# A change to a kernel

A Trainium2 kernel in raw Bass. Each change is traced through the code before it is run; then its result is given, and at the end why.

## The inputs

From the reference program:

~~~python
kernel_name = 'mk_flamingo_gated_d2_seqx_r8_19c38b'
~~~

The reference program's inputs, by name, type and shape:

~~~text
x: float32 [8, 128, 512]
ctx_4096: float32 [8, 128, 512]
mask_1x1xSxS2_ff0: float32 [1, 1, 128, 128]
g_xattn: float32 [2]
g_ffn: float32 [2]
L0_xattn_q_proj_w: float32 [4096, 512]
L0_xattn_k_proj_w: float32 [1024, 512]
L0_xattn_v_proj_w: float32 [1024, 512]
L0_xattn_o_proj_w: float32 [512, 4096]
L0_xattn_q_norm_w: float32 [128]
L0_xattn_k_norm_w: float32 [128]
L0_ffn_up: float32 [16, 32, 128]
L0_ffn_down: float32 [16, 128, 32]
L0_ffn_perm: int32 [512]
L1_xattn_Wt: float32 [128, 128]
L1_xattn_Wp: float32 [128, 128]
L1_xattn_Wg: float32 [128, 128]
L1_xattn_Wz: float32 [128, 16]
L1_xattn_gn_w: float32 [128]
L1_xattn_gn_b: float32 [128]
L1_ffn_gate_w: float32 [8, 512]
L1_ffn_gate_b: float32 [8]
L1_ffn_expert_w: float32 [8, 512, 512]
L1_ffn_expert_b: float32 [8, 512]
~~~

## The kernel

This version passes the check below. Parts that the changes do not touch are left out, as marked.

~~~python
from contextlib import ExitStack
import concourse.bass as bass
from concourse.bass import IndirectOffsetOnAxis
from concourse import mybir
F32 = mybir.dt.float32
F32R = mybir.dt.float32r
I32 = mybir.dt.int32
ALU = mybir.AluOpType
ACT = mybir.ActivationFunctionType
LN_EXP_SET = "natural_log_exp_and_others"
AX_X = mybir.AxisListType.X
P = 128
B = 8
HB = B // 2
D = 512
KT = D // P
T = B * P
HG = 4
G = 8
UNITS = G * B
# ... lines 21 to 32 left out
SLOTS = 6
# ... lines 34 to 36 left out
QTOK = 2 * P
HALVES = ((0, HB), (HB, B))
THIRDS = ((0, HB), (HB, HB + 2), (HB + 2, B))
# ... lines 40 to 46 left out
def newton_rsqrt(eng, sem, count, half, seed, tmp, out, three_halves):
# ... lines 48 to 51 left out
    eng.tensor_tensor(tmp, three_halves[:, 0:tmp.shape[1]], tmp, ALU.subtract).then_inc(sem, 1)
# ... lines 53 to 58 left out
def updates_with_stats(dve, s, update, updated, bn_done, mv_done, xval_done, groups):
    for lo, hi in groups:
        for i in range(lo, hi + 2):
            if i < hi:
                update(i).then_inc(updated, 1)
            if lo + 1 <= i <= hi:
                dve.wait_ge(updated, i)
                dve.bn_stats(s.bn[:, i - 1, :], s.x[:, i - 1, :]).then_inc(bn_done, 1)
            if i >= lo + 2:
                dve.wait_ge(bn_done, i - 1)
                dve.bn_aggr(s.mv[:, i - 2, :], s.bn[:, i - 2, :]).then_inc(mv_done, 1)
        layernorm_var(dve, s, mv_done, hi, slice(lo, hi)).then_inc(xval_done, 1)
# ... lines 71 to 73 left out
def layernorm_var(dve, s, step, count, cols):
    dve.wait_ge(step, count)
    return dve.tensor_scalar(s.xval[:, cols], s.mv[:, cols, 1], EPS, 0.5, ALU.add, ALU.mult)
# ... lines 77 to 81 left out
    def sem(self, name):
        self.sems.append(self.nc.alloc_semaphore(name))
        return self.sems[-1]
# ... lines 85 to 87 left out
def project_kv(nc, d, s):
    with ExitStack() as ctx:
# ... lines 90 to 135 left out
        kv_ps = s.ps[0:3]
        kT_ps = s.ps[3:5]
        xT_ps = s.ps[5:7]
# ... lines 139 to 144 left out
        def _(sp):
# ... lines 146 to 149 left out
            for dst, src in ((s.ident[:, :], d.ident), (qw[:, :], d.qw), (kw[:, :], d.kw),
# ... lines 151 to 154 left out
            for dst, src in ((s.up[:, :, :], d.up), (s.down[:, :], d.down), (s.perm_col[:, :], d.perm_col),
                             (s.wt[:, :], d.wt), (s.wzT[:, :], d.wzT), (s.wgT[:, :], d.wgT), (s.wpT[:, :], d.wpT),
                             (s.group_mean[:, :], d.group_mean), (s.gn_w[:, :], d.gn_w), (s.gn_b[:, :], d.gn_b)):
# ... lines 158 to 184 left out
        def _(act):
# ... lines 186 to 192 left out
            act.activation(s.tgates[:, :], s.gates[:, :], ACT.Tanh).then_inc(gates_ready, 1)
# ... lines 194 to 227 left out
        def _(pool):
            pool.memset(s.c15[:, :], 1.5).then_inc(s.c15_set, 1)
            pool.wait_ge(s.c15_set, 1)
            for i in range(NK):
                pool.wait_ge(sumsq_done, i + 1)
                reached(pool, rstd_done, i)
                pool.tensor_scalar(val[:, i % 2, :], ss[:, i % 2, :], 0.5 / P, 0.5 * EPS, ALU.mult, ALU.add)\
# ... lines 235 to 244 left out
        def _(dve):
            dve.memset(s.eps[:, :], EPS).then_inc(s.eps_set, 1)
            def split_w(w, kts):
                for kt in kts:
# ... lines 249 to 256 left out
                    dve.tensor_tensor(w_lo[:, w % 2, kt, :], w_raw[:, w % 2, kt, :],
                                      w_hi[:, w % 2, kt, :].bitcast(F32), ALU.subtract).then_inc(w_lo_done, 1)
            for kt in range(KT):
                split_w(0, [kt])
                dve.wait_ge(ctx_hi_done, kt + 1)
                dve.tensor_tensor(ctx_lo[:, kt, 0:HALF], ctx_raw[:, kt, 0:HALF], ctx_hi[:, kt, 0:HALF].bitcast(F32),
                                  ALU.subtract).then_inc(ctx_lo_done, 1)
            dve.wait_ge(small_ld, 16 * 5)
            dve.tensor_tensor(qkw[:, :], qw[:, :], kw[:, :], ALU.mult).then_inc(qkw_done, 1)
            for kt in range(KT):
                dve.wait_ge(ctx_hi_done, KT + kt + 1)
                dve.tensor_tensor(ctx_lo[:, kt, HALF:T], ctx_raw[:, kt, HALF:T], ctx_hi[:, kt, HALF:T].bitcast(F32),
                                  ALU.subtract).then_inc(ctx_lo_done, 1)
            dve.wait_ge(qkw_done, 1)
            for i in range(NU):
# ... lines 272 to 294 left out
                if i == HB + B:
                    dve.wait_ge(stats_step, 2 * B)
                    dve.tensor_scalar(xval[:, :], mv[:, :, 1], EPS, 0.5, ALU.add, ALU.mult).then_inc(xval_done, 1)
                if XT0 - 1 <= i < XT0 - 1 + B:
# ... lines 299 to 301 left out
                    dve.tensor_scalar(xln[:, n % 2, :], s.x[:, n, :], mv[:, n, 0:1], xrstd[:, n:n + 1],
                                      ALU.subtract, ALU.mult).then_inc(xln_done, 1)
                if XT0 <= i < XT0 + B:
                    n = i - XT0
                    dve.wait_ge(xT_hi_done, n + 1)
                    dve.tensor_tensor(s.xT_lo[:, :, n * P:(n + 1) * P], blocks(xT_ps[n % 2][:, :]),
                                      s.xT_hi[:, :, n * P:(n + 1) * P].bitcast(F32), ALU.subtract)\
                        .then_inc(xT_lo_done, 1)
        @block.tensor
        def _(pe):
            for i in range(NU):
# ... lines 313 to 318 left out
                tok = slice(b * P, (b + 1) * P)
                for kt in range(KT):
# ... lines 321 to 324 left out
                    hi, lo = w_hi[:, w % 2, kt, :], w_lo[:, w % 2, kt, :]
                    pe.matmul(kv_ps[i % 3][:, :], ctx_hi[:, kt, tok], hi, start=(kt == 0), stop=False)
                    pe.matmul(kv_ps[i % 3][:, :], ctx_lo[:, kt, tok], hi, start=False, stop=False)
                    last = pe.matmul(kv_ps[i % 3][:, :], ctx_hi[:, kt, tok], lo, start=False, stop=(kt == KT - 1))
                last.then_inc(kv_done, 1)
                if 2 <= i < NK + 2:
# ... lines 331 to 335 left out
                    for h in range(HG):
                        last = pe.transpose(kT_ps[n % 2][:, h * P:(h + 1) * P], k_sb[:, n % 2, h * P:(h + 1) * P],
                                            s.ident[:, :])
                    last.then_inc(kT_done, 1)
                if XT0 <= i < XT0 + B:
# ... lines 341 to 343 left out
                    for kt in range(KT):
                        last = pe.transpose(xT_ps[n % 2][:, kt * P:(kt + 1) * P], xln[:, n % 2, kt * P:(kt + 1) * P],
                                            s.ident[:, :])
# ... lines 347 to 349 left out
def attention(nc, d, s, block):
    with ExitStack() as ctx:
# ... lines 352 to 392 left out
        ss_done, same_done, picked_done = m.sem("ss_done"), m.sem("same_row_done"), m.sem("ss_picked")
        sumsq_done, ln_done, seed_done = m.sem("q_sumsq"), m.sem("q_ln"), m.sem("q_seeded")
        newton, rstd_done = m.sem("q_newton"), m.sem("q_rstd_done")
        half_done = m.sem("q_half_done")
        qT_copied = m.sem("qT_copied")
        s_done, masked, max_done = m.sem("s_done"), m.sem("masked"), m.sem("max_done")
        exp_done, rsum_done, p_done = m.sem("exp_done"), m.sem("rsum_done"), m.sem("p_done")
        pT_done, pT_hi_done, pT_lo_done = m.sem("pT_done"), m.sem("pT_hi_done"), m.sem("pT_lo_done")
# ... lines 401 to 406 stand in the diff
            return isinstance(g, int) and g == G - 1 and b == last
        q_ps, o_ps = s.ps[0:2], s.ps[2:4]
        ss_ps, s_ps, pT_ps, oT_ps = s.ps[4], s.ps[5], s.ps[6], s.ps[7]
        def run(eng, stages, last_stages):
            def step(g, odd, b):
                last = isinstance(g, int) and 8 * g + b >= UNITS - QAHEAD
                for stage, ahead in last_stages if last else stages:
                    u = 8 * g + b + ahead
                    if not isinstance(u, int) or 0 <= u < UNITS:
# ... lines 416 to 430 left out
        LN2_LAST = {HB - 1: slice(0, HB), HB + 1: slice(HB, HB + 2), B - 1: slice(HB + 2, B)}
        C45 = LN2_LAST[HB + 1]
        def unit_of(b):
            return b // HB, b % HB, slice(b // HB * HALF, (b // HB + 1) * HALF)
        @block.sync
        def _(sp):
# ... lines 437 to 479 left out
            sp.dma_start(s.ctx_nat[:, :, :], d.ctx).then_inc(s.ctx_nat_ld, 16)
        @block.scalar
        def _(act):
            act.wait_ge(qeps_set, 1)
            def oT_split(u, b, g, odd):
                act.wait_ge(pv_done, u + 1)
# ... lines 486 to 502 left out
            def pT_split(u, b, g, odd):
                act.wait_ge(pT_done, u + 1)
                reached(act, pv_done, u)
# ... lines 506 to 522 left out
            def v_split(u, b, g, odd):
                reached(act, v_ld[b // 4], 16 * g)
                reached(act, pv_done, u - 3)
# ... lines 526 to 563 left out
            def copy_z(*bs):
                for n in bs:
# ... lines 566 to 579 left out
        def _(pool):
            def v_split(u, b, g, odd):
                pool.wait_ge(v_hi_done, u + 1)
                pool.tensor_tensor(v_lo[:, b % 4, :], v_raw[:, b, :], v_hi[:, b % 4, :].bitcast(F32), ALU.subtract)\
# ... lines 584 to 588 left out
            def wq_split(kt):
                def stage(u, b, g, odd):
# ... lines 591 to 593 left out
                    pool.tensor_tensor(wq_lo[odd][:, kt, :], wq_raw[:, kt, :], wq_hi[odd][:, kt, :].bitcast(F32),
                                       ALU.subtract).then_inc(wq_lo_done, 1)
                return stage
            def wo_split(h):
                def stage(u, b, g, odd):
# ... lines 599 to 601 left out
                    pool.tensor_tensor(wo_lo[odd][:, h, :], wo_raw[:, h, :], wo_hi[odd][:, h, :].bitcast(F32),
                                       ALU.subtract).then_inc(wo_lo_done, 1)
# ... lines 604 to 614 left out
            def normalise_x(n):
                pool.tensor_scalar(xln2[:, n, :], s.x[:, n, :], mv[:, n, 0:1], s.xrstd[:, n:n + 1],
                                   ALU.subtract, ALU.mult).then_inc(xln_done[0], 1)
# ... lines 618 to 638 left out
        def _(dve):
# ... lines 640 to 643 left out
            dve.wait_ge(s.ones_set, 3)
            dve.tensor_copy(s.ones_r[:, :], s.ones[:, :]).then_inc(s.ones_set, 1)
            for k in range(EXTRA):
                dve.memset(s.steps[:, k:k + 1], float(P * (k + 1))).then_inc(s.ones_set, 1)
            dve.tensor_reduce(same[:, :], s.ident[:, :].rearrange("p (q t) -> p t q", t=ROWS), axis=AX_X, op=ALU.add)\
# ... lines 649 to 654 stand in the diff
                dve.tensor_tensor(oT_lo[:, :], oT_ps[:, :], oT_hi[:, :].bitcast(F32), ALU.subtract)\
                    .then_inc(oT_lo_done, 1)
            def mask_max(u, b, g, odd):
                c, bb, _ = unit_of(b)
                dve.wait_ge(s_done, u + 1)
# ... lines 660 to 662 left out
                for h in range(HG):
                    cols = slice(h * P, (h + 1) * P)
                    last = dve.scalar_tensor_tensor(out=p_sb[:, b % 2, cols], in0=s_ps[:, cols],
                                                    scalar=rstd[:, c, h * HB + bb:h * HB + bb + 1], in1=mask[:, :],
                                                    op0=ALU.mult, op1=ALU.add)
# ... lines 668 to 671 left out
            def pick_sums(u, b, g, odd):
# ... lines 673 to 678 left out
                dve.tensor_tensor(picked[:, :, :], blocks(ss_ps[:, :], HG * HB),
                                  same[:, :].unsqueeze(1).to_broadcast([P, HG * HB, ROWS]), ALU.mult).then_inc(picked_done, 1)
                dve.wait_ge(picked_done, half + 1)
                reached(dve, ln_done, half - 1)
                dve.tensor_reduce(ss[:, c, :], picked[:, :, :], axis=AX_X, op=ALU.add).then_inc(sumsq_done, 1)
            def q_half(u, b, g, odd):
# ... lines 685 to 689 left out
                dve.tensor_scalar(val[:, c, :], ss[:, c, :], 0.5, 0.5 * P * EPS, ALU.mult, ALU.add).then_inc(half_done, 1)
# ... lines 691 to 694 left out
            def pT_split(u, b, g, odd):
                dve.wait_ge(pT_hi_done, u + 1)
                dve.tensor_tensor(pT_lo[:, :], pT_ps[:, :], pT_hi[:, :].bitcast(F32), ALU.subtract)\
                    .then_inc(pT_lo_done, 1)
            def accumulate(u, b, g, odd):
                dve.wait_ge(o_done, u + 1)
                reached(dve, acc_done, u)
                dve.scalar_tensor_tensor(out=s.x[:, b, :], in0=o_ps[b % 2][:, :], scalar=s.tgates[:, 0:1],
                                         in1=s.x[:, b, :], op0=ALU.mult, op1=ALU.add).then_inc(acc_done, 1)
# ... lines 704 to 709 left out
            def split_bias(u, b, g, odd):
                if isinstance(g, int) and g == 0 and b == B - 1:
                    dve.wait_ge(s.exp_b_split, 1)
                    dve.tensor_tensor(s.exp_b_lo[:, :], s.exp_b[:, :], s.exp_b_hi[:, :].bitcast(F32), ALU.subtract)\
# ... lines 714 to 720 left out
            def normalise_ln2(u, b, g, odd):
                if after(u, b, g, HB - 1):
# ... lines 723 to 725 left out
                    for n in (2, 3):
                        dve.tensor_scalar(xln2[:, n, :], s.x[:, n, :], mv[:, n, 0:1], s.xrstd[:, n:n + 1],
                                          ALU.subtract, ALU.mult).then_inc(xln_done[1], 1)
            def normalise_ln2_45(u, b, g, odd):
                if after(u, b, g, HB + 1):
                    dve.wait_ge(xrstd_done, 2)
                    for n in (HB, HB + 1):
                        dve.tensor_scalar(xln2[:, n, :], s.x[:, n, :], mv[:, n, 0:1], s.xrstd[:, n:n + 1],
                                          ALU.subtract, ALU.mult).then_inc(xln_done[1], 1)
# ... lines 735 to 743 left out
        def _(pe):
# ... lines 745 to 754 left out
            def q_proj(u, b, g, odd):
# ... lines 756 to 758 left out
                head = slice(h * P, (h + 1) * P)
                for kt in range(KT):
                    if b == 0 and not (isinstance(g, int) and g == 0):
                        pe.wait_ge(wq_lo_done, 4 * g - 3 + kt)
                    hi, lo = wq_hi[odd][:, kt, head], wq_lo[odd][:, kt, head]
                    xh, xl = s.xT_hi[:, kt, toks], s.xT_lo[:, kt, toks]
                    pe.matmul(q_ps[b % 2][:, :], hi, xh, start=(kt == 0), stop=False)
                    pe.matmul(q_ps[b % 2][:, :], hi, xl, start=False, stop=False)
                    last = pe.matmul(q_ps[b % 2][:, :], lo, xh, start=False, stop=(kt == KT - 1))
                last.then_inc(q_done, 1)
            def sum_squares(u, b, g, odd):
# ... lines 770 to 773 left out
                reached(pe, picked_done, 2 * g + b // HG)
# ... lines 775 to 779 left out
            def p_transpose(u, b, g, odd):
                pe.wait_ge(p_done, u + 1)
                reached(pe, pT_lo_done, u)
                for h in range(HG):
                    last = pe.transpose(pT_ps[:, h * P:(h + 1) * P], p_sb[:, b % 2, h * P:(h + 1) * P],
                                        s.ident[:, :])
# ... lines 786 to 799 left out
            def values(u, b, g, odd):
# ... lines 801 to 807 left out
                pe.matmul(oT_ps[:, :], v_hi[:, b % 4, :], pT_lo[:, :], start=False, stop=True).then_inc(pv_done, 1)
            def transpose_x(u, b, g, odd):
                if after(u, b, g, HB - 1):
                    pe.wait_ge(s.z_copied[1], 1)
                    pe.wait_ge(squared, UNITS)
                    pe.wait_ge(qT_copied, UNITS)
                    pe.wait_ge(picked_done, UNITS // HG)
                    pe.wait_ge(masked, UNITS)
                    for n in range(HB):
                        pe.wait_ge(xln_done[n // 2], n % 2 + 1)
                        for kt in range(KT):
                            last = pe.transpose(xT_ps[n][:, kt * P:(kt + 1) * P], xln2[:, n, kt * P:(kt + 1) * P],
                                                s.ident[:, :])
                        last.then_inc(xT_done, 1)
            def transpose_x45(u, b, g, odd):
                if after(u, b, g, HB + 1):
                    pe.wait_ge(xT_copied[1], 3)
                    pe.wait_ge(xT_copied[0], 1)
                    for n in (HB, HB + 1):
                        pe.wait_ge(xln_done[1], n - 1)
                        for kt in range(KT):
                            last = pe.transpose(xT_ps[n - 2][:, kt * P:(kt + 1) * P], xln2[:, n, kt * P:(kt + 1) * P],
                                                s.ident[:, :])
# ... lines 831 to 833 left out
            def z01(u, b, g, odd):
                if after(u, b, g, B - 2):
                    pe.wait_ge(s.ctx_nat_ld, 16)
                    pe.wait_ge(squared, UNITS)
                    pe.wait_ge(qT_copied, UNITS)
# ... lines 839 to 854 left out
def middle(nc, d, s, block):
    with ExitStack() as ctx:
# ... lines 857 to 860 left out
        xT, yU, xg, yT = s.xT2, s.yU, s.xg, s.yT
# ... lines 862 to 864 left out
        dev = m.sb("dev", [P, B])
# ... lines 866 to 869 left out
        newton, xrstd_done = s.xnewton2, s.xrstd2_done
        xln_done, xT_done, xT_copied = s.xln2_done, s.xT2_done, s.xT2_copied
        ctx_nat_ld = s.ctx_nat_ld
        xT_stored = [m.sem(f"xT2_stored{c}") for c in range(3)]
        gathered = [m.sem(f"xg_gathered{n}") for n in range(3 * KT)]
# ... lines 875 to 881 stand in the diff
        dev_step, gvar_done, gvar_copied = m.sem("dev_step"), m.sem("gvar_done"), m.sem("gvar_copied")
        col_step = m.sem("col_step")
        y_done, x_done, xval3_done = m.sem("y_done"), m.sem("x2_done"), m.sem("xval3_done")
        bn_done, mv_done = m.sem("bn3_done"), m.sem("mv3_done")
        xln3_ln, xseed3_done, xrstd3_done = m.sem("xln3_ln"), m.sem("xseed3_done"), m.sem("xrstd3_done")
        newton4, negm_done = m.sem("newton_y"), m.sem("neg_mean3_done")
        newton3, xshift3_done, xln3_done = m.sem("newton3"), m.sem("xshift3_done"), m.sem("xln3_done")
# ... lines 889 to 891 left out
        res_done, ctx_scaled, centred = m.sem("res_done"), m.sem("ctx_scaled"), m.sem("centred")
        s.res_done, s.centred, s.row_done, s.p_done, s.att_done = res_done, centred, row_done, p_done, att_done
        s.g_copied3, s.yrstd_done, s.xln3_done = g_copied, yrstd_done, xln3_done
        xT_ps, z_ps = {6: s.ps[0], 7: s.ps[1]}, {4: s.ps[6], 5: s.ps[7], 6: s.ps[2], 7: s.ps[3]}
        up_ps = [s.pairs[i] for i in (3, 2, 1)]
        yT_ps, g_ps = s.ps[0:2], s.ps[6:8]
        y_ps, p_ps, sm_ps = [s.ps[i] for i in (0, 2, 3)], [s.ps[i] for i in (4, 5, 0, 2)], s.ps[1]
# ... lines 899 to 904 stand in the diff
            q, jt = divmod(k - KT, KT)
            return jt, slice(HALF + q * QTOK, HALF + (q + 1) * QTOK)
        def hidden(k, j):
            if k < KT:
                return hid[:, 4 * (k % 2) + 2 * j:4 * (k % 2) + 2 * j + 2, :]
            return hid[:, 2 * (k % 4):2 * (k % 4) + 2, :].rearrange("p a (c n) -> p (a c) n", n=QTOK)[:, 2 * j:2 * j + 2, :]
# ... lines 911 to 913 left out
        def _(sp):
            for pair in range(HB):
                c = (0, 0, 1, 2)[pair]
                by_act, by_dve = ((2, 0), (3, 1), (4, 2), (0, 4))[pair]
                reached(sp, xT_copied[1], by_act)
                reached(sp, xT_copied[0], by_dve)
                lo = THIRDS[c][0] * P
# ... lines 921 to 930 stand in the diff
            for e in (4, 5, 0, 1, 2, 3):
                sp.dma_start(s.exp_w[:, e, :, :], d.exp_w[e]).then_inc(s.exp_ld[e // 2], 16)
        @block.scalar
        def _(act):
            def copy_z(b):
# ... lines 936 to 944 left out
            def copy_g(b):
                act.wait_ge(g_done, b + 1)
                act.activation(s.g[:, b, :], g_ps[b % 2][:, :], ACT.Copy).then_inc(g_copied, 1)
            def seed3(c):
                cols = slice(*THIRDS[c])
                act.wait_ge(mv_done, THIRDS[c][1])
                reached(act, xrstd3_done, c)
# ... lines 952 to 960 stand in the diff
            act.preload_act_table(ACT.Gelu)
            for k in range(PACKS):
                toks = pack(k)[1]
                if k < 2:
                    act.wait_ge(xT_done, HB + 2 + 2 * k)
                reached(act, down_done, hidden_free(k))
                for j in range(2):
                    act.wait_ge(up_done, 4 * k + 2 * j + 2)
                    act.activation(hidden(k, j), up_ps[(2 * k + j) % 3][:, :, 0:toks.stop - toks.start], ACT.Gelu)\
# ... lines 970 to 992 stand in the diff
            act.activation(yseed[:, :], yln[:, :], ACT.Exp, scale=-0.5).then_inc(yseed_done, 1)
        @block.gpsimd
        def _(pool):
            def scale_ctx(bs):
                for b in bs:
                    pool.tensor_scalar(ctx_res[:, b, :], s.ctx_nat[:, b, :], s.tgates[:, 1:2], s.tb[:, 0:1],
                                       ALU.mult, ALU.add).then_inc(ctx_scaled, 1)
            def scatter(c, jt):
                lo, hi = THIRDS[c]
                pool.wait_ge(yT_copied, c * KT + jt + 1)
                pool.indirect_dma_start(out=d.yT_scr[c],
                                        out_offset=IndirectOffsetOnAxis(ap=s.perm_col[:, jt:jt + 1], axis=0),
                                        in_=yT[:, jt, lo * P:hi * P], in_offset=None).then_inc(scattered[c], 16)
            def rstd3(c):
                cols = slice(*THIRDS[c])
                pool.wait_ge(xseed3_done, c + 1)
                pool.wait_ge(xval3_done, c + 1)
# ... lines 1010 to 1013 left out
                pool.tensor_tensor(xshift[:, cols], negm[:, cols], xrstd[:, cols], ALU.mult).then_inc(xshift3_done, 1)
            def add_ctx(*bs):
                for b in bs:
                    pool.wait_ge(ctx_scaled, b + 1)
                    pool.wait_ge(x_done, b + 1)
                    pool.tensor_tensor(ctx_res[:, b, :], s.x[:, b, :], ctx_res[:, b, :], ALU.add).then_inc(res_done, 1)
            def gather(c):
                lo, hi = THIRDS[c]
                pool.wait_ge(xT_stored[c], 16 * (hi - lo) // 2)
                for jt in range(KT):
                    pool.indirect_dma_start(out=xg[:, jt, lo * P:hi * P], out_offset=None, in_=d.xT_scr[c],
# ... lines 1025 to 1039 stand in the diff
                scatter(1, jt)
            for jt in range(KT):
                scatter(2, jt)
            add_ctx(0, 1)
# ... lines 1044 to 1052 stand in the diff
                dve.wait_ge(z_done, b + 1)
                dve.tensor_copy(s.z[:, b, :], z_ps[b][:, :]).then_inc(z_copied[0], 1)
            def normalise2(b):
                dve.tensor_scalar(xln2[:, b, :], s.x[:, b, :], mv[:, b, 0:1], xrstd[:, b:b + 1],
                                  ALU.subtract, ALU.mult).then_inc(xln_done[1], 1)
            def copy_xT(b):
                dve.wait_ge(xT_done, b + 1)
                dve.tensor_copy(xT[:, :, b * P:(b + 1) * P], blocks(xT_ps[b][:, :])).then_inc(xT_copied[0], 1)
            def z_stats(b):
                dve.wait_ge(z_copied[0], 1) if b == B - 1 else dve.wait_ge(z_copied[1], b + 1)
# ... lines 1063 to 1070 stand in the diff
            dve.wait_ge(xrstd_done, 3)
            normalise2(6)
            normalise2(7)
            copy_z(7)
            copy_xT(6)
            copy_xT(7)
            z_stats(0)
            for k in range(PACKS):
                jt, toks = pack(k)
                dve.wait_ge(down_done, k + 1)
                dve.tensor_copy(yT[:, jt, toks], yT_ps[k % 2][:, 0:toks.stop - toks.start]).then_inc(yT_copied, 1)
                if k < B - 1:
                    z_stats(k + 1)
            def update_x(b):
                dve.wait_ge(y_done, b + 1)
                return dve.scalar_tensor_tensor(out=s.x[:, b, :], in0=y_ps[b % 3][:, :], scalar=s.tgates[:, 2:3],
                                                in1=s.x[:, b, :], op0=ALU.mult, op1=ALU.add)
            def negate_mean(c):
                cols = slice(*THIRDS[c])
                dve.tensor_scalar(negm[:, cols], mv[:, cols, 0], -1.0, None, ALU.mult).then_inc(negm_done, 1)
            def product(b):
                dve.wait_ge(p_done, b + 1)
                reached(dve, row_done, b - 1)
                dve.wait_ge(g_copied, b + 1)
# ... lines 1095 to 1123 stand in the diff
                product(b)
            dve.wait_ge(att_done, 1)
            dve.wait_ge(gvar_copied, 1)
            dve.tensor_tensor(yu[:, :], att_ps[:, 0:B], s.gvar[:, :], ALU.mult).then_inc(att_step, 1)
            dve.wait_ge(att_step, 1)
            dve.tensor_tensor(yvar[:, :], att_ps[:, 0:B], yu[:, :], ALU.mult).then_inc(att_step, 1)
            dve.tensor_scalar(att[:, :], att_ps[:, 0:B], 16.0, s.tw[:, 0:1], ALU.mult, ALU.mult).then_inc(att_step, 1)
            dve.wait_ge(att_step, 2)
            dve.tensor_scalar(yval[:, :], yvar[:, :], EPS, 0.5, ALU.add, ALU.mult).then_inc(yval_done, 1)
# ... lines 1133 to 1138 left out
        @block.tensor
        def _(pe):
            def z_product(b):
                pe.matmul(z_ps[b][:, :], mT[:, :], s.ctx_nat[:, b, :], start=True, stop=True).then_inc(z_done, 1)
            def g_product(b):
# ... lines 1144 to 1150 stand in the diff
                                        yU[:, kt, b * P:(b + 1) * P], s.ident[:, :])
                last.then_inc(y_done, 1)
            def p_product(b):
                pe.wait_ge(xln3_done, b + 1)
                if b in (2, 3):
                    pe.wait_ge(x_done, b + 5)
                reached(pe, row_done, b - 3)
                pe.matmul(p_ps[b % 4][:, :], s.wpT[:, :], xln[:, b % HB, :], start=True, stop=True)\
                    .then_inc(p_done, 1)
            pe.wait_ge(s.pT_lo_done, UNITS)
            z_product(4)
            pe.wait_ge(s.oT_lo_done, UNITS)
            z_product(5)
            pe.wait_ge(s.acc_done, UNITS)
            z_product(6)
            z_product(7)
            def transpose_x(b):
                pe.wait_ge(xln_done[1], b - 1)
                pe.wait_ge(s.z_copied[1], b - 3)
                for kt in range(KT):
                    last = pe.transpose(xT_ps[b][:, kt * P:(kt + 1) * P], xln2[:, b, kt * P:(kt + 1) * P], s.ident[:, :])
                last.then_inc(xT_done, 1)
            def up(k):
                jt, toks = pack(k)
                pe.wait_ge(gathered[jt if k < KT else k], 16)
                for i in range(HG):
# ... lines 1177 to 1186 left out
                    rows = slice(FD * i, FD * (i + 1))
                    pe.matmul(up_ps[(2 * k + i // 2) % 3][:, i % 2, 0:toks.stop - toks.start], s.up[rows, jt, :],
                              xg[rows, jt, toks], start=True, stop=True).then_inc(up_done, 1)
            def down(k):
                jt, toks = pack(k)
# ... lines 1192 to 1195 left out
                for i in range(HG):
                    hh = HG * jt + i
# ... lines 1198 to 1203 left out
            transpose_x(7)
            for k in range(1, PACKS):
                up(k)
                down(k - 1)
            down(PACKS - 1)
# ... lines 1209 to 1234 stand in the diff
                p_product(b)
            pe.wait_ge(row_done, B)
            pe.matmul(att_ps[:, 0:B], s.group_mean[:, :], row[:, :], start=True, stop=True).then_inc(att_done, 1)
def experts(nc, d, s, block):
    with ExitStack() as ctx:
# ... lines 1240 to 1254 left out
        x3_done, bn_done, mv_done = m.sem("x3_done"), m.sem("bn4_done"), m.sem("mv4_done")
# ... lines 1256 to 1263 left out
        scattered, xs_ld = m.sem("scattered"), [m.sem(f"xs_ld{i}") for i in range(SLOTS)]
# ... lines 1265 to 1270 left out
        x3T_ps, logit_ps = [s.ps[i] for i in (2, 3, 4, 5)], (s.ps[1], s.ps[0])
        gateT_ps = rank_ps = s.ps[6:8]
        xsT_ps, y_ps = [s.ps[i] for i in (4, 5)], [s.ps[i] for i in (0, 2, 3)]
        count_ps = s.ps[1]
        warm_ps = s.ps[6]
# ... lines 1276 to 1284 left out
        def _(sp):
# ... lines 1286 to 1288 left out
            sp.wait_ge(scattered, 16 * B)
# ... lines 1290 to 1304 left out
        def _(act):
            def seed(c):
                cols = slice(c * HB, (c + 1) * HB)
                act.wait_ge(mv_done, HB * (c + 1))
# ... lines 1309 to 1353 left out
        def _(pool):
            def rstd(c):
                cols = slice(c * HB, (c + 1) * HB)
# ... lines 1357 to 1360 left out
            def scatter(c):
                pool.wait_ge(xshift_done, c + 1)
                pool.wait_ge(pos_done, c + 1)
                for b in range(c * HB, (c + 1) * HB):
                    pool.indirect_dma_start(out=d.sorted_rows, out_offset=IndirectOffsetOnAxis(ap=pos_i[:, b:b + 1], axis=0),
                                            in_=xrow[:, b, :], in_offset=None).then_inc(scattered, 16)
# ... lines 1367 to 1381 left out
        def _(dve):
            over = lambda ap, n=HB: ap.unsqueeze(1).to_broadcast([P, n, E])
            def update(b):
                dve.wait_ge(s.res_done, b + 1)
                dve.scalar_tensor_tensor(out=xrow[:, b, 0:D], in0=s.z[:, b, :], scalar=s.a_col[:, b:b + 1],
                                         in1=s.ctx_res[:, b, :], op0=ALU.mult, op1=ALU.add).then_inc(x3_done, 1)
            def stats(b):
                dve.wait_ge(x3_done, b + 1)
                dve.bn_stats(s.bn[:, b, :], xrow[:, b, 0:D]).then_inc(bn_done, 1)
            def aggregate(b):
                dve.wait_ge(bn_done, b + 1)
                dve.bn_aggr(mv[:, b, :], s.bn[:, b, :]).then_inc(mv_done, 1)
            def shift(c):
                dve.wait_ge(xrstd_done, c + 1)
                cols = slice(c * HB, (c + 1) * HB)
                dve.scalar_tensor_tensor(out=xrow[:, cols, SHIFT], in0=mv[:, cols, 0], scalar=-1.0, in1=xrow[:, cols, RSTD],
                                         op0=ALU.mult, op1=ALU.mult).then_inc(xshift_done, 1)
            def choose(c):
                cols, n = slice(c * HB, (c + 1) * HB), 5 * c
# ... lines 1401 to 1405 left out
                dve.tensor_tensor(logit[:, cols, :], logit[:, cols, :], over(s.gate_b[:, :]), ALU.add).then_inc(gate_step, 1)
# ... lines 1407 to 1412 left out
                dve.scalar_tensor_tensor(out=cand[:, cols, :], in0=cand[:, cols, :], scalar=float(E),
                                         in1=over(s.eid[:, :]), op0=ALU.mult, op1=ALU.add).then_inc(gate_step, 1)
# ... lines 1415 to 1420 left out
                dve.tensor_reduce(hot_sum[:, c, :], hot[:, cols, :].rearrange("p b e -> p e b"), axis=AX_X, op=ALU.add)\
                    .then_inc(hot_summed, 1)
            def position(c):
                cols = slice(c * HB, (c + 1) * HB)
                dve.wait_ge(rank_done, c + 1)
                dve.tensor_tensor(place[:, cols, :], rank_ps[c][:, 0:HB * E].rearrange("p (b e) -> p b e", b=HB),
                                  over(s.base[:, :]), ALU.add).then_inc(place_step, 1)
# ... lines 1428 to 1430 left out
                dve.tensor_reduce(pos[:, cols], place[:, cols, :], axis=AX_X, op=ALU.add).then_inc(pos_summed, 1)
                dve.wait_ge(pos_summed, c + 1)
                dve.tensor_copy(pos_i[:, cols], pos[:, cols]).then_inc(pos_done, 1)
            def half_var(c):
                dve.wait_ge(mv_done, HB * (c + 1))
                dve.tensor_scalar(xval[:, c * HB:(c + 1) * HB], mv[:, c * HB:(c + 1) * HB, 1], EPS, 0.5, ALU.add, ALU.mult)\
                    .then_inc(xval_done, 1)
            def list_tiles():
# ... lines 1439 to 1442 left out
                dve.tensor_reduce(tiles[:, :], fuller[:, :, :], axis=AX_X, op=ALU.add).then_inc(list_step, 1)
# ... lines 1444 to 1447 left out
                dve.tensor_reduce(end[:, :], below[:, :, :], axis=AX_X, op=ALU.add).then_inc(list_step, 1)
# ... lines 1449 to 1452 left out
                dve.tensor_reduce(tile_e[:, :], past[:, :, 0:E - 1], axis=AX_X, op=ALU.add).then_inc(list_step, 1)
# ... lines 1454 to 1456 left out
                dve.tensor_reduce(begin[:, :], past[:, :, 0:E - 1], axis=AX_X, op=ALU.add).then_inc(list_step, 1)
                dve.tensor_copy(tile_i[:, :], tile_e[:, :]).then_inc(tile_done, 1)
                dve.scalar_tensor_tensor(out=tile_row[:, :], in0=tile_e[:, :], scalar=float(T), in1=s.extra_row[:, :],
                                         op0=ALU.mult, op1=ALU.add).then_inc(list_step, 1)
                dve.wait_ge(list_step, 9)
                dve.scalar_tensor_tensor(out=tile_row[:, :], in0=begin[:, :], scalar=-float(P), in1=tile_row[:, :],
                                         op0=ALU.mult, op1=ALU.add).then_inc(list_step, 1)
                dve.wait_ge(list_step, 10)
                dve.tensor_copy(row_i[:, :], tile_row[:, :]).then_inc(tile_done, 1)
            def split_w(n):
                e = ORDER[n]
                for kt in range(KT):
                    dve.wait_ge(w_hi_done, KT * n + kt + 1)
                    dve.tensor_tensor(s.ew_lo[:, e, kt, :], s.exp_w[:, e, kt, :], s.ew_hi[:, e, kt, :].bitcast(F32),
                                      ALU.subtract).then_inc(w_lo_done, 1)
# ... lines 1472 to 1511 left out
            def split_x(t):
                dve.wait_ge(xsT_hi_done, t + 1)
                dve.tensor_tensor(xsT_lo[:, t % 2, :], xsT_ps[t % 2][:, :], xsT_hi[:, t % 2, :].bitcast(F32),
                                  ALU.subtract).then_inc(xsT_lo_done, 1)
            def add_y(t):
                slot = t % SLOTS
                dve.wait_ge(y_done, t + 1)
                dve.scalar_tensor_tensor(out=xs[:, slot, 0:D], in0=y_ps[t % 3][:, :], scalar=s.tgates[:, 3:4],
                                         in1=xs[:, slot, 0:D], op0=ALU.mult, op1=ALU.add).then_inc(res_done, 1)
# ... lines 1521 to 1525 left out
        def _(pe):
            def transpose_x3(b):
                pe.wait_ge(x3_done, b + 1)
                reached(pe, x3T_copied, b - 3)
                for kt in range(KT):
                    last = pe.transpose(x3T_ps[b % 4][:, kt * P:(kt + 1) * P], xrow[:, b, kt * P:(kt + 1) * P], s.ident[:, :])
                last.then_inc(x3T_done, 1)
                keep_warm(2)
            def keep_warm(n):
                for i in range(n):
                    pe.matmul(logit_ps[1][:, 0:P], s.ident[:, :], s.g[:, 0, 0:P], start=True, stop=True)
# ... lines 1537 to 1561 left out
            def ranks(c):
                pe.wait_ge(hot_done, c + 1)
                cols = lambda k: slice(k * E, HB * E)
# ... lines 1565 to 1585 left out
            def transpose_tile(t):
                pe.wait_ge(xn_done, t + 1)
                reached(pe, xsT_lo_done, t - 1)
                for kt in range(KT):
                    last = pe.transpose(xsT_ps[t % 2][:, kt * P:(kt + 1) * P], xn[:, t % 2, kt * P:(kt + 1) * P], s.ident[:, :])
                last.then_inc(xsT_done, 1)
            def multiply(t):
# ... lines 1593 to 1604 left out
                for kt in range(KT):
                    if t < E:
                        pe.wait_ge(w_lo_done, KT * t + kt + 1)
                    cols = slice(kt * P, (kt + 1) * P)
# ... lines 1609 to 1615 left out
def flamingo(nc, a, out):
# ... lines 1617 to 1622 left out
    d.ident, d.qw, d.kw, d.mask = a["ident"], a["q_norm"], a["k_norm"], a["mask"]
# ... lines 1624 to 1627 left out
    d.wt, d.wzT, d.wgT, d.wpT = a["wt"], a["wzT"], a["wgT"], a["wpT"]
    d.group_mean, d.gn_w, d.gn_b = a["group_mean"], a["gn_w"], a["gn_b"]
# ... lines 1630 to 1637 left out
    d.xT_scr = [nc.dram_tensor(f"xT_scr{c}", (D, (hi - lo) * P), F32, kind="Internal").ap()
                for c, (lo, hi) in enumerate(THIRDS)]
    d.yT_scr = [nc.dram_tensor(f"yT_scr{c}", (D, (hi - lo) * P), F32, kind="Internal").ap()
                for c, (lo, hi) in enumerate(THIRDS)]
# ... lines 1642 to 1645 left out
    with ExitStack() as ctx:
# ... lines 1647 to 1649 left out
        s.ps = [s.pairs[i // 2][:, i % 2, :] for i in range(8)]
# ... lines 1651 to 1659 left out
        s.xT2 = s.yU = s.at("xT2", [P, KT, T], 112)
# ... lines 1661 to 1664 left out
        s.ident = m.sb("ident_sb", [P, P])
        s.gates, s.tgates = m.sb("gates", [P, 4]), m.sb("tgates", [P, 4])
# ... lines 1667 to 1670 left out
        s.wt, s.wzT, s.wgT, s.mT = (m.sb(n, [P, P]) for n in ("wt", "wzT", "wgT", "mT"))
        s.wpT, s.group_mean, s.perm_col = m.sb("wpT", [P, P]), m.sb("group_mean", [P, P]), m.sb("perm_col", [P, KT], I32)
        s.up, s.down = m.sb("up", [P, KT, P]), m.sb("down", [P, D])
        s.gn_w, s.gn_b, s.tw, s.tb = (m.sb(n, [P, 1]) for n in ("gn_w", "gn_b", "tw", "tb"))
        s.zmv, s.gmean, s.gvar = m.sb("zmv", [P, B, 2]), m.sb("gmean", [P, B]), m.sb("gvar", [P, B])
        s.nmean, s.a_col = m.sb("nmean", [P, B]), m.sb("a_col", [P, B])
# ... lines 1677 to 1681 left out
        s.ones, s.steps, s.fold = m.sb("ones", [P, P]), m.sb("steps", [P, EXTRA]), m.sb("fold", [P, E])
        s.ones_r = m.sb("ones_r", [P, P], F32R)
        s.exp_b = s.at("exp_b", [E, D], 112)
        s.exp_b_hi, s.exp_b_lo = s.at("exp_b_hi", [E, D], 114, F32R), s.at("exp_b_lo", [E, D], 116, F32R)
        s.recycled_flag, s.recycled = m.sb("recycled_flag", [P, 1]), m.sem("recycled")
# ... lines 1687 to 1693 stand in the diff
        s.xln2_done, s.xT2_done = [m.sem(f"xln2_done{i}") for i in range(3)], m.sem("xT2_done")
        s.xT2_copied = [m.sem(f"xT2_copied{i}") for i in range(2)]
        with ExitStack() as stage:
            with ExitStack() as weights:
                w = Mem(nc, weights)
# ... lines 1699 to 1714 left out
def kernel(**inputs):
# ... lines 1716 to 1723 left out
    arrays = {
# ... lines 1725 to 1741 left out
        "wgT": i["L1_xattn_Wg"].T,
        "wpT": i["L1_xattn_Wp"].T,
        "gn_w": i["L1_xattn_gn_w"].reshape(P, 1),
        "gn_b": i["L1_xattn_gn_b"].reshape(P, 1),
# ... lines 1746 to 1749 left out
        "ident": np.eye(P, dtype=np.float32),
# ... lines 1751 to 1768 left out
~~~

## The check

Each version is built for the chip and then run in the instruction-level simulator with its race detector on. The run must end, and the outputs must be finite and agree with the reference within bounds. A version can fail by a data race, a semaphore race, a deadlock, NaN or inf, wrong values, a read of memory that it has not written, or a refusal by the build. The simulator fills memory that was never written with NaN and refuses most reads of bytes that still belong to an earlier tile. The race detector takes semaphore waits and drains, with what follows from them, as order. Queue order serves between TensorE's matmuls and transposes, except in the row-tile case below; on another engine it does not order a compute instruction's write after an earlier compute instruction's read, whatever the distance. It also counts as data races, when nothing orders them, two engines on one PSUM bank and 32-partition quadrant, reads included; two matmuls from different row tiles of one tiling mode into one bank and quadrant; and two Pool instructions in which different Q7 cores both read or both write the same 16 partitions, the cores being counted from each operand's start partition. A wait on an engine's compute instruction covers its earlier compute instructions. Most reads of SBUF or PSUM bytes last written under another tensor's name are refused, padding included.

## Change 1, to the kernel above

~~~diff
--- before.py
+++ after.py
@@ -401,6 +401,7 @@
         pv_done, oT_hi_done, oT_lo_done = m.sem("pv_done"), m.sem("oT_hi_done"), m.sem("oT_lo_done")
         o_done, acc_done = m.sem("o_done"), m.sem("acc_done")
         s.stage_sems = m.sems
+        s.pv_done, s.picked_done = pv_done, picked_done
         s.q_done, s.o_done, s.acc_done, s.pT_lo_done, s.oT_lo_done = q_done, o_done, acc_done, pT_lo_done, oT_lo_done
         xT_ps, z_ps = [s.ps[i] for i in (0, 1, 4, 5)], [s.ps[i] for i in (0, 3, 0, 1)]
         def after(u, b, g, last):
@@ -649,6 +650,8 @@
                 .then_inc(same_done, 1)
             dve.wait_ge(same_done, 1)
             dve.wait_ge(mT_done, 1)
+            dve.tensor_tensor(s.tw[:, :], s.gn_w[:, :], s.tgates[:, 1:2], ALU.mult).then_inc(s.cols_set, 1)
+            dve.tensor_tensor(s.tb[:, :], s.gn_b[:, :], s.tgates[:, 1:2], ALU.mult).then_inc(s.cols_set, 1)
             dve.tensor_copy(s.mT[:, :], oT_ps[:, 0:P]).then_inc(mT_copied, 1)
             def oT_split(u, b, g, odd):
                 dve.wait_ge(oT_hi_done, u + 1)
@@ -875,7 +878,7 @@
         up_done, gelu_done, down_done = m.sem("up_done"), m.sem("gelu_done"), m.sem("down_done")
         yT_copied = m.sem("yT_copied")
         scattered = [m.sem(f"yT_scattered{c}") for c in range(3)]
-        yU_ld = [m.sem(f"yU_ld{i}") for i in range(3)]
+        yU_ld = [m.sem(f"yU_ld{i}") for i in range(B // 2)]
         z_done, z_copied = s.z_done, s.z_copied
         g_done, g_copied = m.sem("g_done"), m.sem("g_copied")
         zbn_done, zmv_done, gmean_done = m.sem("zbn_done"), m.sem("zmv_done"), m.sem("gmean_done")
@@ -899,6 +902,7 @@
         att_ps = s.ps[6]
         PACKS = 3 * KT
         C67 = slice(HB + 2, B)
+        WARM = 12
         def pack(k):
             if k < KT:
                 return k, slice(0, HALF)
@@ -921,10 +925,14 @@
                 tok = slice(pair * QTOK, (pair + 1) * QTOK)
                 sp.dma_start(d.xT_scr[c][:, tok.start - lo:tok.stop - lo].rearrange("(k p) n -> p k n", p=P),
                              xT[:, :, tok]).then_inc(xT_stored[c], 16)
-            for c, (lo, hi) in enumerate(THIRDS):
-                sp.wait_ge(scattered[c], 16 * KT)
-                sp.dma_start(yU[:, :, lo * P:hi * P], d.yT_scr[c].rearrange("(k p) n -> p k n", p=P))\
-                    .then_inc(yU_ld[c], 16)
+            for i in range(B // 2):
+                c = max(i - 1, 0)
+                if i != 1:
+                    sp.wait_ge(scattered[c], 16 * KT)
+                lo = THIRDS[c][0] * P
+                tok = slice(i * QTOK, (i + 1) * QTOK)
+                sp.dma_start(yU[:, :, tok], d.yT_scr[c][:, tok.start - lo:tok.stop - lo].rearrange("(k p) n -> p k n", p=P))\
+                    .then_inc(yU_ld[i], 16)
             for e in (6, 7):
                 sp.dma_start(s.exp_w[:, e, :, :], d.exp_w[e]).then_inc(s.exp_ld[e // 2], 16)
             sp.wait_ge(y_done, B)
@@ -952,9 +960,9 @@
                 act.activation(xln3[:, cols], mv[:, cols, 1], ACT.Ln, bias=s.eps[:, 0:1]).then_inc(xln3_ln, 1)
                 act.wait_ge(xln3_ln, c + 1)
                 act.activation(xseed[:, cols], xln3[:, cols], ACT.Exp, scale=-0.5).then_inc(xseed3_done, 1)
-            def normalise3(c):
-                act.wait_ge(xshift3_done, c + 1)
-                for b in range(*THIRDS[c]):
+            def normalise3(*bs):
+                for b in bs:
+                    act.wait_ge(xshift3_done, 1 if b < HB else b // 2)
                     reached(act, p_done, b - HB + 1)
                     act.activation(xln[:, b % HB, :], s.x[:, b, :], ACT.Identity, bias=xshift[:, b:b + 1],
                                    scale=xrstd[:, b:b + 1]).then_inc(xln3_done, 1)
@@ -970,23 +978,27 @@
                         .then_inc(gelu_done, 1)
             act.preload_act_table_set(LN_EXP_SET)
             def centre(*bs):
-                act.wait_ge(col_step, 3)
+                act.wait_ge(col_step, 1)
                 for b in bs:
                     act.activation(s.z[:, b, :], s.z[:, b, :], ACT.Identity, bias=s.nmean[:, b:b + 1]).then_inc(centred, 1)
-            for b in range(5):
-                copy_g(b)
+            copy_g(0)
+            copy_g(1)
+            centre(0, 1)
+            copy_g(2)
+            centre(2, 3, 4, 5)
+            copy_g(3)
+            copy_g(4)
             seed3(0)
             copy_g(5)
+            normalise3(0, 1)
+            seed3(1)
+            normalise3(2, 3)
             copy_g(6)
-            normalise3(0)
-            seed3(1)
-            centre(0, 1)
-            normalise3(1)
+            seed3(2)
+            normalise3(4)
             copy_g(7)
-            seed3(2)
-            centre(2)
-            normalise3(2)
-            centre(3, 4, 5, 6, 7)
+            normalise3(5, 6, 7)
+            centre(6, 7)
             act.wait_ge(att_step, 2)
             act.activation(yln[:, :], yvar[:, :], ACT.Ln, bias=s.eps[:, 0:1]).then_inc(yln_done, 1)
             act.wait_ge(yln_done, 1)
@@ -1025,15 +1037,16 @@
                                             in_offset=IndirectOffsetOnAxis(ap=s.perm_col[:, jt:jt + 1], axis=0))\
                         .then_inc(gathered[c * KT + jt], 16)
             gather(0)
+            pool.wait_ge(ctx_nat_ld, 16)
+            pool.wait_ge(s.cols_set, 2)
+            pool.wait_ge(s.pv_done, UNITS)
+            pool.wait_ge(s.picked_done, UNITS // HG)
+            scale_ctx(range(4))
             gather(1)
-            pool.wait_ge(ctx_nat_ld, 16)
-            pool.wait_ge(col_step, 2)
-            scale_ctx(range(2))
+            scale_ctx(range(4, B))
             gather(2)
-            scale_ctx(range(2, 4))
             for jt in range(KT):
                 scatter(0, jt)
-                scale_ctx(range(4 + jt, 5 + jt))
             nc.clear_and_free_semaphores(s.stage_sems)
             pool.memset(s.recycled_flag[:, :], 0.0).then_inc(s.recycled, 1)
             for jt in range(KT):
@@ -1044,9 +1057,9 @@
             rstd3(0)
             add_ctx(2, 3)
             rstd3(1)
-            add_ctx(4, 5)
+            add_ctx(4)
             rstd3(2)
-            add_ctx(6, 7)
+            add_ctx(5, 6, 7)
         @block.vector
         def _(dve):
             def copy_z(b):
@@ -1063,8 +1076,6 @@
                 dve.bn_stats(zbn[:, b, :], s.z[:, b, :]).then_inc(zbn_done, 1)
                 dve.wait_ge(zbn_done, b + 1)
                 dve.bn_aggr(s.zmv[:, b, :], zbn[:, b, :]).then_inc(zmv_done, 1)
-            dve.tensor_tensor(s.tw[:, :], s.gn_w[:, :], s.tgates[:, 1:2], ALU.mult).then_inc(col_step, 1)
-            dve.tensor_tensor(s.tb[:, :], s.gn_b[:, :], s.tgates[:, 1:2], ALU.mult).then_inc(col_step, 1)
             dve.wait_ge(xseed_done, 3)
             newton_rsqrt(dve, newton, 6, xval[:, C67], xseed[:, C67], xtmp[:, C67], xrstd[:, C67], s.c15)\
                 .then_inc(xrstd_done, 1)
@@ -1095,29 +1106,25 @@
                 dve.tensor_tensor_reduce(out=prod[:, b % 2, :], in0=p_ps[b % 4][:, :], in1=s.g[:, b, :],
                                          scale=1.0, scalar=0.0, op0=ALU.mult, op1=ALU.add,
                                          accum_out=row[:, b:b + 1]).then_inc(row_done, 1)
-            updates_with_stats(dve, s, update_x, x_done, bn_done, mv_done, xval3_done, THIRDS[:1])
-            negate_mean(0)
             dve.wait_ge(gmean_done, 1)
+            dve.tensor_copy(s.gmean[:, :], sm_ps[:, 0:B]).then_inc(dev_step, 1)
+            dve.wait_ge(zmv_done, B)
+            dve.wait_ge(dev_step, 1)
+            dve.tensor_scalar(s.nmean[:, :], s.gmean[:, :], -1.0, None, ALU.mult).then_inc(col_step, 1)
+            dve.tensor_tensor(dev[:, :], s.zmv[:, :, 0], s.gmean[:, :], ALU.subtract).then_inc(dev_step, 1)
+            dve.wait_ge(dev_step, 2)
+            dve.tensor_tensor(dev[:, :], dev[:, :], dev[:, :], ALU.mult).then_inc(dev_step, 1)
+            dve.wait_ge(dev_step, 3)
+            dve.tensor_tensor(dev[:, :], dev[:, :], s.zmv[:, :, 1], ALU.add).then_inc(dev_step, 1)
             dve.wait_ge(s.gate_ld, 16 * GATE_LOADS)
             dve.wait_ge(s.ones_set, 4 + EXTRA)
             dve.scalar_tensor_tensor(out=s.gate_c[:, :, 0:E], in0=sm_ps[:, 320:320 + E].unsqueeze(1).to_broadcast([P, KT, E]),
                                      scalar=-1.0 / D, in1=s.gate_w[:, :, :], op0=ALU.mult, op1=ALU.add)\
                 .then_inc(s.gate_centred, 1)
-            dve.tensor_copy(s.gmean[:, :], sm_ps[:, 0:B]).then_inc(dev_step, 1)
-            dve.wait_ge(zmv_done, B)
-            dve.wait_ge(dev_step, 1)
-            dve.tensor_tensor(dev[:, :], s.zmv[:, :, 0], s.gmean[:, :], ALU.subtract).then_inc(dev_step, 1)
-            dve.tensor_scalar(s.nmean[:, :], s.gmean[:, :], -1.0, None, ALU.mult).then_inc(col_step, 1)
-            dve.wait_ge(dev_step, 2)
-            dve.tensor_tensor(dev[:, :], dev[:, :], dev[:, :], ALU.mult).then_inc(dev_step, 1)
-            dve.wait_ge(dev_step, 3)
-            dve.tensor_tensor(dev[:, :], dev[:, :], s.zmv[:, :, 1], ALU.add).then_inc(dev_step, 1)
-            updates_with_stats(dve, s, update_x, x_done, bn_done, mv_done, xval3_done, THIRDS[1:2])
-            negate_mean(1)
-            product(0)
-            updates_with_stats(dve, s, update_x, x_done, bn_done, mv_done, xval3_done, THIRDS[2:3])
-            negate_mean(2)
-            for b in range(1, B):
+            for c in range(3):
+                updates_with_stats(dve, s, update_x, x_done, bn_done, mv_done, xval3_done, THIRDS[c:c + 1])
+                negate_mean(c)
+            for b in range(B):
                 if b == B - 2:
                     dve.wait_ge(gvar_done, 1)
                     dve.tensor_scalar(s.gvar[:, :], sm_ps[:, 256:256 + B], 256.0, None, ALU.mult).then_inc(gvar_copied, 1)
@@ -1144,7 +1151,7 @@
                 reached(pe, g_copied, b - 1)
                 pe.matmul(g_ps[b % 2][:, :], s.wgT[:, :], s.ctx_nat[:, b, :], start=True, stop=True).then_inc(g_done, 1)
             def transpose_y(b):
-                pe.wait_ge(yU_ld[0 if b < HB else b // 2 - 1], 16)
+                pe.wait_ge(yU_ld[b // 2], 16)
                 reached(pe, x_done, b - 2)
                 for kt in range(KT):
                     last = pe.transpose(y_ps[b % 3][:, kt * P:(kt + 1) * P],
@@ -1209,26 +1216,29 @@
             for b in range(2):
                 g_product(b)
             pe.wait_ge(yT_copied, PACKS)
-            for b in range(HB):
-                transpose_y(b)
             pe.wait_ge(zmv_done, B)
             pe.wait_ge(s.gate_ld, 16 * GATE_LOADS)
             pe.wait_ge(s.ones_set, 4)
             for kt in range(KT):
                 pe.matmul(sm_ps[:, 320:320 + E], s.ones[:, :], s.gate_w[:, kt, 0:E], start=(kt == 0), stop=(kt == KT - 1))
             pe.matmul(sm_ps[:, 0:B], s.group_mean[:, :], s.zmv[:, :, 0], start=True, stop=True).then_inc(gmean_done, 1)
-            for b in range(2, 6):
-                g_product(b)
+            g_product(2)
+            for i in range(WARM):
+                pe.matmul(s.ps[4][:, 0:P], s.ident[:, :], s.wgT[:, :], start=True, stop=True)
+            for b in range(HB):
+                transpose_y(b)
+            g_product(3)
             transpose_y(4)
             transpose_y(5)
+            g_product(4)
+            g_product(5)
+            transpose_y(6)
+            transpose_y(7)
             g_product(6)
             p_product(0)
-            transpose_y(6)
-            transpose_y(7)
             g_product(7)
-            p_product(1)
-            p_product(2)
-            p_product(3)
+            for b in range(1, HB):
+                p_product(b)
             pe.wait_ge(dev_step, 4)
             pe.matmul(sm_ps[:, 256:256 + B], s.group_mean[:, :], dev[:, :], start=True, stop=True).then_inc(gvar_done, 1)
             for b in range(HB, B):
@@ -1687,7 +1697,7 @@
         s.gate_ld, s.gate_centred, s.a_done, s.token_set = m.sem("gate_ld"), m.sem("gate_centred"), m.sem("a_done"), m.sem("token_set")
         s.filled, s.ones_set, s.exp_b_ld = m.sem("filled"), m.sem("ones_set"), m.sem("exp_b_ld")
         s.exp_b_split, s.exp_b_stored = m.sem("exp_b_split"), m.sem("exp_b_stored")
-        s.ctx_nat_ld = m.sem("ctx_nat_ld")
+        s.ctx_nat_ld, s.cols_set = m.sem("ctx_nat_ld"), m.sem("cols_set")
         s.mid_ld, s.z_done, s.z_copied = m.sem("mid_ld"), m.sem("z_done"), [m.sem(f"z_copied{i}") for i in range(2)]
         s.mT_copied, s.xval2_done, s.xln2_ln = m.sem("mT_copied"), m.sem("xval2_done"), m.sem("xln2_ln")
         s.xseed2_done, s.xnewton2, s.xrstd2_done = m.sem("xseed2_done"), m.sem("xnewton2"), m.sem("xrstd2_done")
~~~

### Trace

1. Hunks in order.
- Attention: exports `s.pv_done`, `s.picked_done`.
- Attention DVE: `s.tw`, `s.tb` are now computed here and increment the new `s.cols_set`.
- Middle: `yU_ld` has 4 semaphores instead of 3; `WARM = 12`; SP loads yU in four pieces of 256 columns.
- ACT: `normalise3(*bs)` waits per b; `centre` waits `col_step` 1; copy_g, seed3, normalise3 and centre are reordered.
- Pool: scale_ctx goes to (0..3) after gather(0) and (4..7) after gather(1), with new waits; the add_ctx split changes.
- DVE: the tw/tb writes leave; the gmean/dev chain comes before the updates; gate_c is read last; all products follow all updates.
- PE: `yU_ld[b // 2]`; sm_ps matmuls come first, then 12 warm matmuls into ps[4]; g, y and p are reordered.
- flamingo: allocates `cols_set`.

2. yU loads. i=0: c=0, waits scattered[0] at 64, columns 0:256 of yT_scr[0]. i=1: c=0, no wait, columns 256:512, and the same queue has already passed the wait. i=2: c=1, lo=512, tok 512:768, local 0:256. i=3: c=2, lo=768, local 0:256. The scratch widths are 512, 256 and 256, so all are in bounds. Each load has its own semaphore reaching 16, and transposes of b use b//2, that is 0,0,1,1,2,2,3,3. Overwriting xT is safe: scattered[c] follows the gather, which waited for the xT stores of that third.

3. tw/tb. The inputs are gn_w, gn_b and tgates. tgates was written by ACT in project_kv, before the attention block. The gn loads share one list with wt and wzT, and `dve.wait_ge(mT_done, 1)` stands directly ahead; mT is made from those weights. Partial counts on one semaphore shared by several DMAs in flight together prove nothing by the Trainium skill's page on DMA, so a sound wait for wt must count the whole list. The wait itself is left out. The writes are VectorE on [P,1] SBUF, which is legal. Pool reads after `s.cols_set` 2; DVE reads tw in `att` only after many waits on its own later work.

4. `col_step` now totals 1. Printed waits are `act.wait_ge(col_step, 1)`; Pool's old wait for 2 has gone. Lines 1133 to 1138 are left out, and an old count there would hang; nothing printed shows one.

5. Pool scale_ctx. Does ctx_res cover attention buffers still in use? The layout is left out. gather(0) waits xT_stored[0], which follows transpose_x, and that waited for squared, qT_copied, picked_done and masked in full. The added waits are pv_done 64 and picked_done 64/4 = 16, matching two halves per group over 8 groups. pv_done 64 covers the last reads of v and pT. The removed col_step 2 also proved that all DVE attention work had ended; for oT_lo or accumulate operands that is no longer printed as a wait, though the new waits look chosen for the buffers overlaid. This stays a small unknown.

6. Clearing stage_sems. Pool's new waits on pv_done and picked_done precede the clear on its own queue. The removed col_step 2 had also ordered DVE's attention waits before the clear. What replaces it is scatter(0, jt): `pool.wait_ge(yT_copied, c * KT + jt + 1)`, up to 4, incremented by DVE in middle. That follows down_done (PE) and gelu (ACT), both past their attention waits. `cols_set` is not in the cleared list. Ordered.

7. sm_ps = ps[1]. PE writes columns 320.. and 0..8 after `yT_copied` PACKS, so yT_ps[1] is free. DVE copies 0:B, runs dev to dev_step 4, and only then reads 320.. for gate_c. PE's gvar matmul writes 256.. of the same bank after `dev_step` 4. Can it collide with the gate_c read? dev_step 4 no longer covers gate_c. But PE runs p_product(0) first: xln3_done 1 comes from normalise3(0), after xshift3_done 1, after Pool's xval3_done 1, a DVE instruction issued after gate_c. Also transpose_y(3) waits x_done 1, again after gate_c. A wait on an engine's compute instruction covers its earlier compute instructions, so the read has ended before the gvar write.

8. gmean chain order. tensor_copy gives dev_step 1; the wait for it precedes nmean and dev; the square waits 2; the add waits 3. zmv_done B is waited. ACT's centre then reads nmean, and rewrites s.z in place after z_stats, since nmean's increment follows them on DVE. `centred` still counts b in order 0,1 / 2..5 / 6,7.

9. Warm matmuls into ps[4]. Its last readers are gelus on pairs[2], the last at index 22 of 0..23 (22 % 3 = 1). down(11) consumes hidden from gelus 22 and 23, and PE then waits yT_copied 12. ACT's reads are therefore complete. The operands ident and wgT are fp32 [P,P], the output is 128 columns. p_product(0) later writes the same bank on the same queue with full rows, so TensorE order serves. No other engine touches ps[4] in between.

10. Deadlock, PE against ACT. Let reached wait on the count. PE: g0, g1, gmean, g2 (g_copied 1), y0..y3, g3 (2), y4, y5, g4 (3), g5 (4), y6, y7, g6 (5), p0, g7 (6), p1..p3.
ACT: copy 0, 1, centre(0,1) needs gmean, which PE issues before g2. copy 2 needs g2, then centre, copy 3, copy 4 (g_done 5). g4 needs only copy 2; g5 needs copy 3. y4 and y5 need x_done 2 and 3, from DVE, which waits for no ACT work there. seed3(0) needs mv_done 4. copy 5 needs g5, issued. normalise3(0,1) needs rstd3(0). seed3(1) needs mv_done 6, fed by y4, y5. copy 6 needs g6, whose own wait is copy 4. seed3(2) needs mv_done 8 from y6, y7, issued before g6. normalise3(4) needs p_done 1; p0 needs xln3_done 1. copy 7 needs g7, which needs copy 5. normalise3(7) needs p_done 4; p3 needs xln3_done 4 and x_done 8. All are met.

11. Tail and Pool. p4..p7 need row_done 1..4; DVE product(0) starts after all updates and needs p_done and g_copied only. product(6) comes after gvar_done, which PE issues before p4. Pool: add_ctx(0,1), rstd3(0), add_ctx(2,3), rstd3(1), add_ctx(4) at x_done 5, rstd3(2), rest; each b once, in order. seed3(c) needs xrstd3_done c, given by the preceding rstd3. No cycle.

12. PSUM reuse. y_ps uses ps[0], ps[2], ps[3] with x_done b-2. p2 writes ps[0] after x_done 7 (b=0,3,6 read); p3 writes ps[2] after x_done 8 (1,4,7). att_ps = ps[6] waits row_done 8, whose product(7) waited g_copied 8.

13. normalise3 waits: b<4 waits 1, 4 and 5 wait 2, 6 and 7 wait 3, matching THIRDS. xln slot b%4 is guarded by p_done b-3.

14. Weighing. No fault is found in printed lines. The semaphore total rises by two and cannot be formed. The riskiest new access is the gate_c read of sm_ps against the gvar matmul, closed by p_product's `pe.wait_ge(xln3_done, b + 1)`; next is the earlier ctx_res write, resting on `pool.wait_ge(s.pv_done, UNITS)` and an unseen layout. The forecast is a pass.

Verdict before the run: it passes the check (chance of passing: 80 in 100).

### Result

The version passed the check. It also gave the right result on a Trainium2 chip.

## Why change 1 passed

A near version failed with a data race:

~~~text
RaceCondition: Single-core race (core 0)
WRITE(z_56) without proper synchronization with prior op READ(z_56) which is PE instruction #2938, but this WRITE is only synchronized with PE instructions through #2928.
Prior Instruction I-7828 :  PE Matmult out=[dt.float32@banks2_set:[[1024, 128], [1, 128]]] in=[dt.float32@z_56_set:[[4096, 128], [1, 128]], dt.float32@ident_sb_set:[[128, 128], [1, 128]]] start_tensor_calc=True stop_tensor_calc=True tile_size=(128, 128) tile_position=(0, 0) 
[cut]
~~~

From that version to this one:

~~~diff
--- before.py
+++ after.py
@@ -1225,5 +1225,5 @@
             g_product(2)
             for i in range(WARM):
-                pe.matmul(s.ps[4][:, 0:P], s.ident[:, :], s.z[:, 0, 0:P], start=True, stop=True)
+                pe.matmul(s.ps[4][:, 0:P], s.ident[:, :], s.wgT[:, :], start=True, stop=True)
             for b in range(HB):
                 transpose_y(b)
~~~

The delicate place is the filler matmuls after `g_product(2)`. They follow the group-mean matmul on the PE queue, and that matmul's `gmean_done` already releases DVE to compute `s.nmean` and raise `col_step`. ACT then passes `act.wait_ge(col_step, 1)`, and `centre(0, 1)` rewrites `s.z` in place. That wait covers PE only through the group-mean matmul, so a later PE read of `s.z` would be unordered.

The printed filler avoids this by reading `s.ident` and `s.wgT`, which nothing printed here rewrites, into `s.ps[4]`, whose gelu readers are done before `pe.wait_ge(yT_copied, PACKS)` passes.

The near version read `s.z[:, 0, 0:P]` instead. Its message names a PE matmul reading `z_56` and `ident_sb`, #2938, while the write is covered only through #2928. The write instruction is cut from the message. It is likely `centre` for b = 0, and #2928 likely the matmul that raised `gmean_done`.

The deciding rule is the check's, shown in the message: a wait on an engine's compute instruction covers that engine's compute instructions up to the one that incremented, not later ones. A compute write needs a wait or an explicit drain, or what follows from them, that covers every earlier read of the same bytes by another engine. The near version on a chip: not run.

The trace in hindsight. The forecast was right. Step 9 came closest to the deciding fact: "The operands ident and wgT are fp32 [P,P]". It closed the output bank but never asked whether another engine rewrites an operand meanwhile. Step 8 had the other half, that ACT's `centre` "rewrites s.z in place", but checked it only against `z_stats`, not against PE reads after the group-mean matmul. Step 7's gate_c closing holds: `transpose_y(3)` needs `x_done` 1, issued on DVE after that read.

Steps 3, 4 and 5 rested partly on left-out lines. The pass settles for the simulator step 4's doubt about an old `col_step` count and step 5's about the layout, and step 14's about semaphore space.

To carry over. When filler matmuls are added, or an in-place rewrite is moved earlier, check each filler operand for a writer on another engine and see whether that writer's wait covers PE beyond the filler. An unused result does not excuse the read.
